# Graph attention followed by top-2 routed experts, residual and layer normalisation

A Trainium2 kernel in raw Bass, and a series of changes to it. Each change is traced through the code, then its result is given.

The kernel runs every graph through an attention phase whose steps are staggered over loop bodies k on Pool, ACT, PE and DVE, then scatters each token's rows into expert bins in HBM. An expert phase walks NT = 8G + 30 tiles of 128 rows: SP loads tokens and stores results, PE multiplies, and ACT and DVE finish each tile into the ring `y`. Pool gathers the two results of every token into `yy`, and DVE sums and normalises them per graph at the tile indices in `STATS`, `CENTRE` and `FINAL`, with ACT's square root at `ROOT` and SP's store at `STORE`. Graphs that do not fit inside the tile loop are finished behind it, the last one in two halves. Named semaphores with explicit counts order everything, and the buffers of `graph_only` give up their bytes to later allocations.

## The inputs

The reference program's inputs, by name, type and shape:

~~~text
x: float32 [16, 512, 128]
adj: int32 [16, 512, 512]
L0_gnn_W: float32 [128, 128]
L0_gnn_a_1: float32 [128, 1]
L0_gnn_a_2: float32 [128, 1]
L0_gnn_a_12: float32 [128, 128]
L0_gnn_W_1: float32 [128, 128]
L0_gnn_W_2: float32 [128, 128]
L0_ffn_gate_w: float32 [128, 16]
L0_ffn_gate_b: float32 [16]
L0_ffn_w1: float32 [16, 128, 256]
L0_ffn_b1: float32 [16, 256]
L0_ffn_w2: float32 [16, 256, 128]
L0_ffn_b2: float32 [16, 128]
L0_ffn_gamma: float32 [128]
L0_ffn_beta: float32 [128]
~~~

## The kernel

This version passes the check below. Parts that the changes do not touch are left out, as marked.

~~~python
from contextlib import ExitStack
import concourse.bass as bass
from concourse import mybir
F32 = mybir.dt.float32
BF16 = mybir.dt.bfloat16
I32 = mybir.dt.int32
U32 = mybir.dt.uint32
ALU = mybir.AluOpType
ACT = mybir.ActivationFunctionType
AX_X = mybir.AxisListType.X
P = 128
ALPHA = 0.2
NEG_INF = -9e15
EPS = 1e-5
def graph_attention_and_routed_experts(nc, x, adj, W, a_1, a_2, a_12, W_1, W_2, gate_w, gate_b, w1, b1, w2, b2,
                                       gamma, beta, out):
    G, N, D = x.shape
    TPG = N // P
    TILES = G * TPG
    TOK = G * N
    E, _, F = w1.shape
    FC = F // P
    K = 2
    assert D == P and N == 512 and FC == 2 and E == 16
    META = 1
    ROW = D + META
    TU = 16
    XS = 28
    YS = 16
    CH = 16
    BT = 4
    WS = 12
    NB = 8
    GROUPS = ((0, 10), (10, G))
    FULL = [(g1 - g0) * N * K // P for g0, g1 in GROUPS]
    REAL = [f + E - 1 for f in FULL]
    NT = sum(REAL)
    PLACES = [f + E for f in FULL]
    XT = sum(PLACES)
    SQ = 32
    XC = [-(-p // SQ) for p in PLACES]
    assert XT % TU == 0 and PLACES[0] % TU == 0
    TURNS = XT // TU
    BATCHES = -(-NT // BT)
    PER = 8
    SG = 3
    SD = 23
    YB = 6
    AB = 2
    VB = 4
    RB = 4
    PARTS = 3
    LAST_PARTS = ((0, 2), (2, 4))
    BURST = 4
    bins = [nc.dram_tensor(f"expert_bins_{u}", (sum(PLACES[:u + 1]) * P, ROW), F32, kind="Internal").ap()
            for u in range(2)]
    results = nc.dram_tensor("expert_results", (XT * P, D), F32, kind="Internal").ap()
    bias_parts = nc.dram_tensor("bias_parts", (PARTS, E, D), BF16, kind="Internal").ap()
    with ExitStack() as ctx:
        def sb(name, shape, dt=F32):
            return ctx.enter_context(nc.sbuf_tensor(name, shape, dt))
        def sem(name):
            return ctx.enter_context(nc.semaphore(name))
        bank = [ctx.enter_context(nc.psum_tensor(f"bank{i}", [P, 512], F32)) for i in range(8)]
# ... lines 65 to 76 left out
        WT = sb("WT", [P, D])
# ... lines 78 to 100 left out
        with ExitStack() as graph_only:
            adj_sb = graph_only.enter_context(nc.sbuf_tensor("adj_sb", [P, TPG, N], I32))
            no_edge = graph_only.enter_context(nc.sbuf_tensor("no_edge", [P, TPG, N], BF16))
            relu4 = graph_only.enter_context(nc.sbuf_tensor("relu4", [P, 2, N], F32))
            prob = graph_only.enter_context(nc.sbuf_tensor("prob", [P, TPG, N], F32))
            vh = graph_only.enter_context(nc.sbuf_tensor("vh", [P, 2, TPG, 2 * D], F32))
            z = graph_only.enter_context(nc.sbuf_tensor("z", [P, TPG, D], F32))
            z_exp = graph_only.enter_context(nc.sbuf_tensor("z_exp", [P, TPG, D], F32))
# ... lines 109 to 111 left out
        feat = sb("feat", [P, TPG, D])
        featT = sb("featT", [P, 2, N])
        qT = sb("qT", [P, 2, N])
        probT = sb("probT", [P, TPG, N])
        rinv = sb("rinv", [P, TPG])
        bn = sb("bn", [P, 2 * TPG, 6])
        mv = sb("mv", [P, 2 * TPG, 2])
        var_eps = sb("var_eps", [P, 2 * TPG])
        rstd = sb("rstd", [P, 2 * TPG])
        feat_shift = sb("feat_shift", [P, TPG])
        row_out = sb("row_out", [P, RB, K, TPG, ROW])
        slots = sb("slots", [P, G, TPG, K], U32)
        x2T = sb("x2T", [P, N])
        logit = sb("logit", [P, TPG, E])
        top = sb("top", [P, TPG, 8])
        top_no = sb("top_no", [P, TPG, 8], U32)
        onehot = sb("onehot", [P, TPG * K, E])
        member = sb("member", [P, TPG, E], BF16)
        over = sb("over", [P, G + 1, E])
# ... lines 131 to 184 left out
        s_blank, s_blank_bins = sem("blank_rows_made"), [[sem(f"bins_blanked_{u}_{c}") for c in range(PLACES[u] // CH)] for u in range(2)]
        s_blank_results = sem("unused_place_blanked")
        s_xg = [sem(f"tokens_loaded_{u}") for u in range(XS // BT)]
        s_tx, s_xgt = sem("xgT_done"), sem("xgT_copied")
        s_mm1, s_hr = sem("hidden_done"), sem("hidden_relu_made")
        s_w1 = sem("expert_w1_copied")
        s_mm2, s_y = sem("expert_out_done"), sem("expert_out_made")
        s_st = [sem(f"results_stored_{u}") for u in range(SG)]
        s_place = sem("places_made")
        s_gap, s_gtanh = sem("gap_made"), sem("gate_tanh_made")
        s_yy = [sem(f"results_loaded_{u}") for u in range(YB)]
        s_fvar = sem("final_var_made")
        s_sum, s_fs, s_beta = sem("tokens_summed"), sem("final_stats"), sem("beta_added")
        s_centred, s_fmv, s_frs, s_fo = sem("final_centred"), sem("final_mean_var"), sem("final_rstd"), sem("final_made")
        s_root, s_newton = sem("final_root_made"), sem("final_rstd_steps")
        s_out = sem("out_stored")
        s_b2, s_cut, s_parts = sem("b2_loaded"), sem("b2_cut_steps"), sem("b2_parts_stored")
        s_cleared, s_b2_sum = sem("b2_sum_cleared"), sem("b2_parts_loaded")
        s_yy_late, s_half_out = sem("late_results_loaded"), sem("last_half_made")
        s_settled = {name: sem(f"waited_{name}") for name in ("Pool", "DVE")}
        def wait_for(eng, s, value):
            if not isinstance(value, int) or value > 0:
                eng.wait_ge(s, value)
        def settle(eng):
            eng.sem_inc(s_settled[eng.engine.name], 1)
        def tiles_of(array, k):
            return array[:, k * TPG:(k + 1) * TPG] if isinstance(k, int) else array[:, bass.ds(k * TPG, TPG)]
        def xg_of(k):
            return x_sb[:, k * TPG:(k + 1) * TPG, :] if isinstance(k, int) else x_sb[:, bass.ds(k * TPG, TPG), :]
        def tile_at(array, k, i):
            t = k * TPG + i
            return array[:, bass.ds(t, 1)] if not isinstance(t, int) else array[:, t:t + 1]
        class Steps:
            def __init__(self, eng, s, turn, each, done=0):
                self.eng, self.s, self.turn, self.each, self.n = eng, s, turn, each, done
            def did(self, ins):
                ins.then_inc(self.s, 1)
                self.n += 1
            def wait(self):
                self.eng.wait_ge(self.s, self.turn * self.each + self.n)
            def end(self):
                assert self.n == self.each, (self.n, self.each)
        def turns(body, after=3):
            for k in range(-2, G + after):
                body(k, k % 2, k // 2)
        def has(k, back):
            return not isinstance(k, int) or 0 <= k - back < G
# ... lines 232 to 240 left out
            def __init__(self, eng, table, high):
                self.eng, self.table, self.high = eng, table, high
                self.held = {}
# ... lines 244 to 251 left out
            def of(self, t):
                self.fetch(t // TU)
                return self.held[t // TU][0][t % TU]
            def ahead(self, t):
                if t % TU == TU // 2:
                    self.fetch(t // TU + 1)
        LAG = 3
        def pos(t):
            return t if t < REAL[0] else t - REAL[0] + PLACES[0]
        STATS = {g: 46 + 10 * g for g in range(G - 2)}
        CENTRE = {g: n + 1 for g, n in STATS.items()}
        FINAL = {g: n + 5 for g, n in STATS.items()}
        ROOT = {g: n + 7 for g, n in STATS.items()}
        STORE = {g: n + 28 for g, n in STATS.items()}
        def graph_at(t, where):
            found = [g for g, n in where.items() if n == t]
            return found[0] if found else None
        def begun(where, end):
            return sum(n < end for n in where.values())
        def group_of(t):
            u = 0 if t < REAL[0] else 1
            return (t - REAL[0] * u + 1) // PER + u * (REAL[0] // PER + 1)
        def last_tile(g):
            u = 0 if g < GROUPS[0][1] else 1
            return min(8 * (g - GROUPS[u][0] + 1) + E - 1, REAL[u]) - 1 + REAL[0] * u
        def tiles_for_gather(g, n):
            paced = last_tile(0) + 1 + (g * TPG * K + n) // BURST * (BURST + 1)
            return min(max(last_tile(g) + 1, paced), NT)
        def last_group(g):
            return group_of(last_tile(g))
        def chunks_used(u, g):
            def upto(n):
                return -(-min(8 * n + E - 1, REAL[u]) // CH) if n else 0
            n = g - GROUPS[u][0]
            return range(upto(n), upto(n + 1))
        TOKEN_BANKS, HIDDEN_BANKS, OUT_BANKS = (4, 5), (0, 1, 2, 3), (6, 7)
        ONE_OUT = 5
        def batch(b):
            return range(BT * b, min(BT * b + BT, NT))
        def loads(b):
            u = REAL[0]
            parts = (range(BT * b, min(BT * b + BT, u)), range(max(BT * b, u), batch(b)[-1] + 1))
            return [r for r in parts if len(r)]
        def loaded(eng, b):
            ring = XS // BT
            eng.wait_ge(s_xg[b % ring], 16 * sum(len(loads(c)) for c in range(b % ring, b + 1, ring)))
        def y_slot(t):
            return (pos(t) + 1) % YS
        def slot_user(t):
            return max((o for o in range(t) if pos(o) <= pos(t) - YS), default=-1)
        def stored_as(t):
            f = 0 if t < REAL[0] else REAL[0]
            return range(t, min(t + 2, f + REAL[f > 0])) if (t - f) % 2 else range(f, f + 1) if t == f else None
        def stored(eng, q):
            done = [t for t in range(NT) if stored_as(t) and group_of(t) <= q and group_of(t) % SG == q % SG]
            eng.wait_ge(s_st[q % SG], 16 * len(done))
        def pairs(b):
            return range(2 * b, 2 * b + len(batch(b)) // 2)
        def tokens_bank(b):
            return TOKEN_BANKS[b % 2]
        def hidden_bank(p):
            return HIDDEN_BANKS[p % 4]
        def out_bank(b):
            return OUT_BANKS[0] if b < ONE_OUT else OUT_BANKS[(b - ONE_OUT + 1) % 2]
        def out_user(b):
            return b - 1 if b < ONE_OUT else -1 if b == ONE_OUT else b - 2
        def xT_of(t):
            return bank[tokens_bank(t // BT)][:, t % BT * P:(t % BT + 1) * P]
        def hidden_of(t, c):
            o = t % 2 * F + c * P
            return bank[hidden_bank(t // 2)][:, o:o + P]
        def out_psum(t):
            return bank[out_bank(t // BT)][:, t % BT * D:(t % BT + 1) * D]
        def sums_of(g):
            return acc[:, g % AB, :]
        LATE = 5
        SPLIT_AT = 9
        CUTS = 5
        GATE_STEPS, SLOT_STEPS = 3, 6
        def bin_wait(eng, g):
            if g >= 0:
                eng.wait_ge(s_bin[g % RB], 16 * K * TPG * (g // RB + 1))
        block = ctx.enter_context(nc.Block())
        @block.sync
        def _(sp):
            x_v = x.rearrange("g (i p) d -> g p i d", p=P)
            adj_v = adj.rearrange("g (i p) j -> g p i j", p=P)
            def bcast(v, n):
                return v.rearrange("(a n) -> a n", a=1).to_broadcast((P, n))
            def load_x(g):
                sp.dma_start(xg_of(g), x_v[g]).then_inc(s_x[g % 3], 16)
            def load_adj(g):
                wait_for(sp, s_mask, g)
                sp.dma_start(adj_sb[:, :, :], adj_v[g]).then_inc(s_adj, 16)
            def blank(u, c):
                at = (c * CH + (PLACES[0] if u else 0)) * P
                sp.dma_start(bins[u][at:at + CH * P, :].rearrange("(p t) r -> p t r", p=P),
                             xg[:, 0:CH, :]).then_inc(s_blank_bins[u][c], 16)
# ... lines 350 to 360 left out
            for g in range(1, G):
# ... lines 362 to 368 left out
                if g == 2:
                    sp.dma_start(b1_rows[:, :], b1.rearrange("e (c p) -> (e c) p", p=P)).then_inc(s_late, 16)
                    sp.dma_start(gamma_all[:, :], bcast(gamma, D)).then_inc(s_late, 16)
                    sp.dma_start(beta_all[:, :], bcast(beta, D)).then_inc(s_late, 16)
                if g == 4:
# ... lines 374 to 389 left out
            def store(g):
                sp.wait_ge(s_fo, g + 1)
                sp.dma_start(out_v[g], xg_of(g)).then_inc(s_out, 16)
            def load_tokens(b):
                for r in loads(b):
                    u = 0 if r[0] < REAL[0] else 1
                    if r[0] in (0, REAL[0]):
                        for g in range(GROUPS[u][1] - RB, GROUPS[u][1]):
                            bin_wait(sp, g)
                    wait_for(sp, s_y, r[-1] - XS + 1)
                    v = r[0] % XS
                    sp.dma_start(xg[:, v:v + len(r), :],
                                 bins[u][pos(r[0]) * P:(pos(r[-1]) + 1) * P, :].rearrange("(t p) r -> p t r", p=P)).then_inc(
                        s_xg[r[0] // BT % (XS // BT)], 16)
            def store_results(t):
                r = stored_as(t)
                if r:
                    sp.wait_ge(s_y, r[-1] + 1)
                    v = y_slot(t)
                    sp.dma_start(results[pos(t) * P:(pos(r[-1]) + 1) * P, :].rearrange("(t p) d -> p t d", p=P),
                                 y[:, v:v + len(r), :]).then_inc(s_st[group_of(t) % SG], 16)
            for n in range(NT + SD):
                if n < NT and n % BT == 0:
                    load_tokens(n // BT)
                if n >= SD:
                    store_results(n - SD)
                if graph_at(n, STORE) is not None:
                    store(graph_at(n, STORE))
            for g in range(begun(STORE, NT + SD), G - 1):
                store(g)
            for c, (i0, i1) in enumerate(LAST_PARTS):
                sp.wait_ge(s_half_out, c + 1)
                sp.dma_start(out_v[G - 1][:, i0:i1, :], xg_of(G - 1)[:, i0:i1, :]).then_inc(s_out, 16)
            sp.wait_ge(s_out, 16 * (G + 1))
        @block.gpsimd
        def _(pool):
            nc.gpsimd.memset(ident[:, :], 0.0)
            nc.gpsimd.memset(before_bf[:, :], 1.0)
            nc.gpsimd.memset(ones_bf[:, :], 1.0)
            nc.gpsimd.memset(ones[:, :], 1.0)
            nc.gpsimd.memset(half[:, :], -0.5).then_inc(s_early, 1)
            pool.wait_ge(s_early, 1)
            nc.gpsimd.affine_select(ident[:, :], ident[:, :], [[-1, P]], ALU.not_equal, 1.0, base=0,
                                    channel_multiplier=1)
            nc.gpsimd.affine_select(before_bf[:, :], before_bf[:, :], [[1, P]], ALU.is_gt, 0.0, base=0,
                                    channel_multiplier=-1).then_inc(s_early, 1)
            pool.wait_ge(s_early, 2)
            nc.gpsimd.tensor_copy(ident_bf[:, :], ident[:, :])
            nc.gpsimd.iota(expert_no[:, :], [[1, E]], base=0, channel_multiplier=0,
# ... lines 439 to 443 left out
            last.then_inc(s_const, 1)
            def rstds(o, n, made, done):
                pool.wait_ge(made, n)
                settle(pool)
                nc.gpsimd.tensor_scalar(var_eps[:, o:o + TPG], mv[:, o:o + TPG, 1:2].rearrange("p a b -> p (a b)"), EPS,
                                        None, ALU.add).then_inc(s_pow[o // TPG], 1)
                pool.wait_ge(s_pow[o // TPG], n)
                if o == 0:
                    wait_for(pool, s_feat, n - 1)
                nc.gpsimd.tensor_tensor(rstd[:, o:o + TPG], var_eps[:, o:o + TPG], half[:, o:o + TPG],
                                        ALU.pow).then_inc(done, 1)
            def scatter_row(g, i, j):
                r = g % RB
                u = 0 if g < GROUPS[0][1] else 1
                if i == 0 and j == 0:
                    for c in chunks_used(u, g):
                        pool.wait_ge(s_blank_bins[u][c], 16)
                nc.gpsimd.indirect_dma_start(bins[u], bass.IndirectOffsetOnAxis(ap=slots[:, g, i, j:j + 1], axis=0),
                                             row_out[:, r, j, i, :], None).then_inc(s_bin[r], 16)
            def after_masked(k, i):
                if has(k, 0):
                    pool.wait_ge(s_em, k * TPG + i + 1)
            def after_prob(k, n):
                if has(k, 0):
                    pool.wait_ge(s_exp, k * TPG + n)
            def body(k, b, h):
                if k == 1:
                    nc.gpsimd.memset(b2_sum[:, :], 0.0).then_inc(s_cleared, 1)
                if k == G + 1:
                    rstds(TPG, k - 1, s_mv2, s_rs2)
                if has(k, 4):
                    pool.wait_ge(s_slot, k - 3)
                    pool.wait_ge(s_row_out, k - 3)
                    settle(pool)
                    scatter_row(k - 4, 0, 0)
                    after_masked(k, 0)
                    scatter_row(k - 4, 0, 1)
                    after_prob(k, 1)
                    scatter_row(k - 4, 1, 0)
                    after_masked(k, 1)
                    scatter_row(k - 4, 1, 1)
                if has(k, -2):
                    rstds(0, k + 3, s_mv1, s_rs1)
                if has(k, 4):
                    scatter_row(k - 4, 2, 0)
                if has(k, 2) and k <= G:
                    rstds(TPG, k - 1, s_mv2, s_rs2)
                if has(k, 4):
                    after_masked(k, 2)
                    scatter_row(k - 4, 2, 1)
                    after_masked(k, 3)
                    scatter_row(k - 4, 3, 0)
                    after_prob(k, 3)
                    scatter_row(k - 4, 3, 1)
            turns(body, 4)
            def gather_results(g):
                b, q = g % YB, last_group(g)
                for old in range(last_group(g - 1) + 1 if g else 0, q + 1):
                    stored(pool, old)
                wait_for(pool, s_sum, g - YB + 1)
                rows = (pos(max(t for t in range(NT) if group_of(t) == q)) + 1) * P
                for i in range(TPG):
                    for j in range(K):
                        pool.wait_ge(s_y, tiles_for_gather(g, i * K + j))
                        done = s_yy_late if g == G - 1 and i >= LAST_PARTS[1][0] else s_yy[b]
                        nc.gpsimd.indirect_dma_start(yy[:, b, i, j * D:(j + 1) * D], None, results[0:rows, :],
                                                     bass.IndirectOffsetOnAxis(ap=slots[:, g, i, j:j + 1],
                                                                               axis=0)).then_inc(done, 16)
            pool.wait_ge(s_blank_results, 16)
            for g in range(G):
                gather_results(g)
        @block.scalar
        def _(act):
            act.dma_start(W_sb[:, :], W).then_inc(s_first_w, 16)
            act.dma_start(a12_sb[:, :], a_12).then_inc(s_first_w, 16)
            act.preload_act_table(ACT.Exp)
            act.dma_start(W21[:, 0:D], W_2).then_inc(s_gnn_w, 16)
            act.dma_start(W21[:, D:2 * D], W_1).then_inc(s_gnn_w, 16)
            def copied(ins):
                ins.then_inc(s_wt_sb, 1)
# ... lines 524 to 530 left out
            def pt_copy(g, i):
                n = g * TPG + i
                act.wait_ge(s_pt, n + 1)
                wait_for(act, s_pv, n + 1 - TPG)
                nc.scalar.copy(probT[:, i, :], bank[2 + i % 2][:, :]).then_inc(s_pto if i % 2 else s_pte, 1)
            def relu(k, i):
                act.wait_ge(s_s, k * TPG + i + 1)
                nc.scalar.activation(relu4[:, i % 2, :], bank[i % 2][:, :], ACT.Relu, scale=4.0).then_inc(s_relu, 1)
            def exps(k, i):
                act.wait_ge(s_em, k * TPG + i + 1)
                nc.scalar.activation(prob[:, i, :], prob[:, i, :], ACT.Exp, bias=row_min[:, i:i + 1], scale=-1.0,
                                     accum_out=tile_at(row_sum, k, i)).then_inc(s_exp, 1)
            def elu_exp(g):
                act.wait_ge(s_z, g + 1)
                nc.scalar.activation(z_exp[:, :, :], z[:, :, :], ACT.Exp).then_inc(s_e, 1)
            def rows_copy(g):
                act.wait_ge(s_x2t, g + 1)
                nc.scalar.copy(x2T[:, :], bank[7][:, :]).then_inc(s_x2t_sb, 1)
# ... lines 549 to 555 left out
            def features_copy(g, b):
                act.wait_ge(s_ft, g + 1)
                nc.scalar.activation(featT[:, b, :], bank[4][:, :], ACT.Identity, bias=ones[:, 0:1]).then_inc(s_ft_sb, 1)
# ... lines 559 to 563 left out
            def rows_out(g):
                act.wait_ge(s_x2n, g + 1)
                nc.scalar.copy(row_out[:, g % RB, 1, :, 0:D], row_out[:, g % RB, 0, :, 0:D]).then_inc(s_row_out, 1)
# ... lines 567 to 580 left out
            def body(k, b, h):
                if has(k, 0):
                    relu(k, 0)
                if has(k, 1):
                    pt_copy(k - 1, 0)
                if has(k, 0):
                    relu(k, 1)
                    exps(k, 0)
                if has(k, 3):
                    rows_copy(k - 3)
                if has(k, 1):
                    pt_copy(k - 1, 1)
                if has(k, 0):
                    products_copy(k, b)
                if has(k, 1):
                    pt_copy(k - 1, 2)
                    pt_copy(k - 1, 3)
                if has(k, 2):
                    elu_exp(k - 2)
                if has(k, 0):
                    exps(k, 1)
                    relu(k, 2)
                if has(k, -1):
                    features_copy(k + 1, 1 - b)
                if has(k, 3):
                    gate_weights(k - 3)
                    rows_out(k - 3)
                if has(k, 0):
                    relu(k, 3)
                if has(k, 0):
                    exps(k, 3)
                if has(k, -1):
                    queries_copy(k + 1, 1 - b)
                if has(k, 0):
                    exps(k, 2)
                if has(k, -2):
                    features(k + 2)
# ... lines 618 to 636 left out
            def final_root_of(g):
                act.wait_ge(s_fvar, g + 1)
                nc.scalar.activation(final_root[:, g % VB, :], final_var[:, g % VB, :], ACT.Sqrt).then_inc(s_root, 1)
            g = G - 1
            pt_copy(g, 0)
# ... lines 642 to 666 left out
                if b == 3:
                    rows_copy(g)
                if b == 4:
                    gate_weights(g)
                    rows_out(g)
                    act.preload_act_table(ACT.Sqrt)
                for t in batch(b):
                    if graph_at(t, ROOT) is not None:
                        final_root_of(graph_at(t, ROOT))
            for g in range(begun(ROOT, NT), G - 1):
                final_root_of(g)
            for c, (i0, i1) in enumerate(LAST_PARTS):
                v = (G - 1) % VB
                act.wait_ge(s_fvar, G + c)
                nc.scalar.activation(final_root[:, v, i0:i1], final_var[:, v, i0:i1], ACT.Sqrt).then_inc(s_root, 1)
        @block.tensor
        def _(pe):
            mm = nc.tensor.matmul
            def keep_warm(n):
                for _ in range(n):
                    mm(bank[7][:, 0:P], ident[:, :], ident[:, :], start=True, stop=True)
            pe.wait_ge(s_const, 1)
            keep_warm(3)
            pe.wait_ge(s_first_w, 16 * 4)
# ... lines 691 to 702 left out
            def prob_transposes(g, i):
                pe.wait_ge(s_exp, g * TPG + i + 1)
                wait_for(pe, s_pto if i % 2 else s_pte, g * 2 + i // 2)
                for c in range(TPG):
                    last = nc.tensor.transpose(bank[2 + i % 2][:, c * P:(c + 1) * P], prob[:, i, c * P:(c + 1) * P],
                                               ident[:, :])
                last.then_inc(s_pt, 1)
            def scores(k, b, i):
                if i == 0:
                    pe.wait_ge(s_mask, k + 1)
                    pe.wait_ge(s_qt_sb, k + 1)
                wait_for(pe, s_em, k * TPG + i - 1)
                mm(bank[i % 2][:, :], ident_bf[:, :], no_edge[:, i, :], start=True, stop=False)
                mm(bank[i % 2][:, :], qT[:, b, i * P:(i + 1) * P], featT[:, b, :], start=False, stop=True).then_inc(s_s, 1)
            def values(g, b, i):
                if i == 0:
                    wait_for(pe, s_z, g)
                    pe.wait_ge(s_hv_sb, 2 * g + 2)
                pe.wait_ge(s_pto if i % 2 else s_pte, g * 2 + i // 2 + 1)
                for c in range(TPG):
                    last = mm(bank[6][:, i * P:(i + 1) * P], probT[:, i, c * P:(c + 1) * P], vh[:, b, c, 0:D],
                              start=(c == 0), stop=(c == TPG - 1))
                last.then_inc(s_pv, 1)
            def ranks(g):
                pe.wait_ge(s_member, g + 1)
                for a in range(TPG + 1):
                    o = bank[7][:, E * (a + 1):E * (a + 2)]
                    for c in range(a):
                        last = mm(o, ones_bf[:, :], member[:, c, :], start=(c == 0), stop=(a == TPG and c == a - 1))
                    if a < TPG:
                        last = mm(o, before_bf[:, :], member[:, a, :], start=(a == 0), stop=True)
                last.then_inc(s_rank, 1)
            def features_products(k, b):
                pe.wait_ge(s_ft_sb, k + 1)
# ... lines 737 to 750 left out
            def logits(g):
# ... lines 752 to 754 left out
                for c in range(TPG):
                    last = mm(bank[7][:, E * (c + 1):E * (c + 2)], x2T[:, c * P:(c + 1) * P], gate_sb[:, :],
                              start=True, stop=True)
                last.then_inc(s_logit, 1)
            def features_transposes(g):
                pe.wait_ge(s_feat, g + 1)
# ... lines 761 to 768 left out
            def query_sums():
                pe.wait_ge(s_M, 3)
                mm(bank[0][:, 0:1], M_sb[:, :], ones[:, 0:1], start=True, stop=True).then_inc(s_wt, 1)
            def body(k, b, h):
                if has(k, 1):
                    prob_transposes(k - 1, 0)
                if has(k, 0):
                    scores(k, b, 0)
                if has(k, 1):
                    prob_transposes(k - 1, 1)
                if has(k, 0):
                    scores(k, b, 1)
                if has(k, 3):
                    rows_transposes(k - 3)
                if has(k, 0):
                    features_products(k, b)
                if has(k, 3):
                    logits(k - 3)
                if has(k, 1):
                    prob_transposes(k - 1, 2)
                    prob_transposes(k - 1, 3)
                    values(k - 1, 1 - b, 0)
                if has(k, 0):
                    scores(k, b, 2)
                if has(k, -1):
                    features_transposes(k + 1)
                if k == -1:
                    query_sums()
                    keep_warm(3)
                if has(k, 3):
                    ranks(k - 3)
                if has(k, 0):
                    scores(k, b, 3)
                if has(k, 1):
                    values(k - 1, 1 - b, 1)
                if has(k, -1):
                    queries(k + 1, 1 - b)
                if k == -1:
                    keep_warm(3)
                if k == G - 1:
                    pe.wait_ge(s_late, 16 * LATE)
                    pe.wait_ge(s_hv_sb, 2 * G)
                    nc.tensor.transpose(bank[5][:, 0:E * FC], b1_rows[:, :], ident[0:E * FC, 0:E * FC]).then_inc(s_b1, 1)
                if has(k, 1):
                    values(k - 1, 1 - b, 2)
                    values(k - 1, 1 - b, 3)
# ... lines 815 to 891 left out
        def _(dve):
            V = nc.vector
            def xt(k, i):
                t = k * TPG + i
                return x_sb[:, t, :] if isinstance(t, int) else x_sb[:, bass.ds(t, 1), :].rearrange("p a d -> p (a d)")
# ... lines 897 to 918 left out
            def inverse_sums(g):
                dve.wait_ge(s_exp, (g + 1) * TPG)
                V.reciprocal(rinv[:, :], tiles_of(row_sum, g)).then_inc(s_rinv, 1)
# ... lines 922 to 969 left out
            def first_stats(g):
                dve.wait_ge(s_x[g % 3], 16 * (g // 3 + 1))
                stats(g, 0, s_bn1, s_mv1)
# ... lines 973 to 985 left out
            def body(k, b, h):
                if k == -2:
                    first_stats(0)
                    feature_shift(0)
                    query_weights()
                    query_bias()
                    return
                if k == -1:
                    first_stats(1)
                    mask(0)
                    feature_shift(1)
                    return
                if k == SPLIT_AT:
                    bias_cut()
                if has(k, 0):
                    scores(k, 0)
                if has(k, 2):
                    elu_parts(k - 2, b)
                if has(k, 0):
                    scores(k, 1)
                if has(k, -2):
                    first_stats(k + 2)
                if k == GROUPS[0][1] + 3:
                    tile_table(0)
                if has(k, 3):
                    gate(k - 3)
                if has(k, 2):
                    elu_sum(k - 2)
                    stats(k - 2, TPG, s_bn2, s_mv2)
                if has(k, 1):
                    inverse_sums(k - 1)
                if has(k, 0):
                    scores(k, 2)
                    scores(k, 3)
                if has(k, -2):
                    feature_shift(k + 2)
                if has(k, -1):
                    mask(k + 1)
                if has(k, 3):
                    slot(k - 3)
                if has(k, 2) and k < G:
                    rows(k - 2)
                if k == G - 2:
                    dve.wait_ge(s_late, 16 * LATE)
                    dve.wait_ge(s_tab_done, 1)
                    experts.fetch(0)
                if k == G - 1:
                    for t in range(4):
                        weights_copy(t)
                    dve.wait_ge(s_b1, 1)
                    V.tensor_copy(b1_cols[:, :], bank[5][:, 0:E * FC]).then_inc(s_b1_cols, 1)
# ... lines 1037 to 1067 left out
                def each(a):
                    return a.rearrange("p (a e) -> p a e", a=1).to_broadcast((P, TPG, E))
# ... lines 1070 to 1106 left out
            def tile_table(u):
# ... lines 1108 to 1116 left out
                tb.did(V.tensor_reduce(segment[u][:, :, 0:1].rearrange("p a b -> p (a b)"), passed[u][:, :, :], AX_X, ALU.add))
                tb.wait()
                tb.did(V.transpose(segment_row[u][:, :], segment[u][:, :, :].rearrange("p a b -> p (a b)")))
                tb.wait()
                tb.did(V.tensor_copy(segment_i[0:1, at:at + PLACES[u]], segment_row[u][0:1, 0:PLACES[u]]))
                tb.wait()
                V.tensor_scalar(expert_i[0:1, at:at + PLACES[u]], segment_i[0:1, at:at + PLACES[u]], E - 1, None,
                                ALU.bitwise_and).then_inc(s_tab_done, 1)
# ... lines 1125 to 1142 left out
            def add_beta(g):
                V.scalar_tensor_tensor(out=xg_of(g), in0=xg_of(g), scalar=-1.0,
                                       in1=beta_all[:, :].rearrange("p (a d) -> p a d", a=1).to_broadcast((P, TPG, D)),
                                       op0=ALU.add, op1=ALU.add).then_inc(s_beta, 1)
            def out_of(t):
                v = t % XS
# ... lines 1149 to 1152 left out
                V.scalar_tensor_tensor(out=y[:, y_slot(t), :], in0=out_psum(t), scalar=xg[:, v, D:D + 1], in1=xg[:, v, 0:D],
                                       op0=ALU.mult, op1=ALU.add).then_inc(s_y, 1)
            def final_stats(g):
                dve.wait_ge(s_yy[g % YB], 16 * TPG * K * (g // YB + 1))
                wait_for(dve, s_fo, g - AB + 1)
                V.tensor_tensor(sums_of(g).rearrange("p (a d) -> p a d", a=TPG), yy[:, g % YB, :, 0:D], yy[:, g % YB, :, D:2 * D],
                                ALU.add).then_inc(s_sum, 1)
                dve.wait_ge(s_sum, g + 1)
                for i in range(TPG):
                    r = V.bn_stats(bn[:, i, :], sums_of(g)[:, i * P:(i + 1) * P])
                r.then_inc(s_fs, 1)
            def final_variance(g):
                dve.wait_ge(s_fs, g + 1)
                for i in range(TPG):
                    r = V.bn_aggr(final_mv[:, g % VB, i, :], bn[:, i, :])
                r.then_inc(s_fmv, 1)
            def variance_eps(g):
                dve.wait_ge(s_fmv, g + 1)
                V.tensor_scalar(final_var[:, g % VB, :], final_mv[:, g % VB, :, 1:2].rearrange("p a b -> p (a b)"), K * K * EPS,
                                None, ALU.add).then_inc(s_fvar, 1)
            def centre(g):
                for i in range(TPG):
                    o = sums_of(g)[:, i * P:(i + 1) * P]
                    r = V.scalar_tensor_tensor(out=o, in0=o, scalar=final_mv[:, g % VB, i, 0:1], in1=gamma_all[:, :],
                                               op0=ALU.subtract, op1=ALU.mult)
                r.then_inc(s_centred, 1)
            def final_sum(g):
                dve.wait_ge(s_frs, g + 1)
                dve.wait_ge(s_centred, g + 1)
                dve.wait_ge(s_beta, g + 1)
                for i in range(TPG):
                    r = V.scalar_tensor_tensor(out=xt(g, i), in0=sums_of(g)[:, i * P:(i + 1) * P],
                                               scalar=final_rstd[:, g % VB, i:i + 1], in1=xt(g, i), op0=ALU.mult, op1=ALU.add)
                r.then_inc(s_fo, 1)
            def final_newton(g):
                n = Steps(dve, s_newton, g, 3)
                v = g % VB
                dve.wait_ge(s_root, g + 1)
                n.did(V.reciprocal(final_rstd[:, v, :], final_root[:, v, :]))
                n.wait()
                n.did(V.scalar_tensor_tensor(out=final_half[:, v, :], in0=final_rstd[:, v, :], scalar=-0.5,
                                             in1=final_rstd[:, v, :], op0=ALU.mult, op1=ALU.mult))
                n.wait()
                n.did(V.tensor_tensor(final_half[:, v, :], final_half[:, v, :], final_var[:, v, :], ALU.mult))
                n.wait()
                V.scalar_tensor_tensor(out=final_rstd[:, v, :], in0=final_half[:, v, :], scalar=1.5,
                                       in1=final_rstd[:, v, :], op0=ALU.add, op1=ALU.mult).then_inc(s_frs, 1)
                n.end()
            g = G - 1
# ... lines 1202 to 1231 left out
                if graph_at(t, STATS) is not None:
                    final_stats(graph_at(t, STATS))
                    final_variance(graph_at(t, STATS))
                    variance_eps(graph_at(t, STATS))
                if graph_at(t, CENTRE) is not None:
                    centre(graph_at(t, CENTRE))
                if graph_at(t, FINAL) is not None:
                    final_newton(graph_at(t, FINAL))
                    final_sum(graph_at(t, FINAL))
            def last_part(c, i0, i1):
                g = G - 1
                b, v, m = g % YB, g % VB, i1 - i0
                if c == 0:
                    dve.wait_ge(s_fo, g)
                    dve.wait_ge(s_yy[b], 16 * TPG * K * (g // YB) + 16 * i1 * K)
                else:
                    dve.wait_ge(s_yy_late, 16 * m * K)
                whole = sums_of(g)[:, i0 * P:i1 * P]
                V.tensor_tensor(whole.rearrange("p (a d) -> p a d", a=m), yy[:, b, i0:i1, 0:D], yy[:, b, i0:i1, D:2 * D],
                                ALU.add).then_inc(s_sum, 1)
                dve.wait_ge(s_sum, g + 1 + c)
                for i in range(i0, i1):
                    r = V.bn_stats(bn[:, i, :], sums_of(g)[:, i * P:(i + 1) * P])
                r.then_inc(s_fs, 1)
                dve.wait_ge(s_fs, g + 1 + c)
                for i in range(i0, i1):
                    r = V.bn_aggr(final_mv[:, v, i, :], bn[:, i, :])
                r.then_inc(s_fmv, 1)
                dve.wait_ge(s_fmv, g + 1 + c)
                V.tensor_scalar(final_var[:, v, i0:i1], final_mv[:, v, i0:i1, 1:2].rearrange("p a b -> p (a b)"), K * K * EPS,
                                None, ALU.add).then_inc(s_fvar, 1)
                for i in range(i0, i1):
                    o = sums_of(g)[:, i * P:(i + 1) * P]
                    r = V.scalar_tensor_tensor(out=o, in0=o, scalar=final_mv[:, v, i, 0:1], in1=gamma_all[:, :],
                                               op0=ALU.subtract, op1=ALU.mult)
                r.then_inc(s_centred, 1)
                n = Steps(dve, s_newton, g + c, 3)
                dve.wait_ge(s_root, g + 1 + c)
                n.did(V.reciprocal(final_rstd[:, v, i0:i1], final_root[:, v, i0:i1]))
                n.wait()
                n.did(V.scalar_tensor_tensor(out=final_half[:, v, i0:i1], in0=final_rstd[:, v, i0:i1], scalar=-0.5,
                                             in1=final_rstd[:, v, i0:i1], op0=ALU.mult, op1=ALU.mult))
                n.wait()
                n.did(V.tensor_tensor(final_half[:, v, i0:i1], final_half[:, v, i0:i1], final_var[:, v, i0:i1], ALU.mult))
                n.wait()
                V.scalar_tensor_tensor(out=final_rstd[:, v, i0:i1], in0=final_half[:, v, i0:i1], scalar=1.5,
                                       in1=final_rstd[:, v, i0:i1], op0=ALU.add, op1=ALU.mult).then_inc(s_frs, 1)
                n.end()
                dve.wait_ge(s_frs, g + 1 + c)
                dve.wait_ge(s_centred, g + 1 + c)
                dve.wait_ge(s_beta, g + 1)
                for i in range(i0, i1):
                    r = V.scalar_tensor_tensor(out=xt(g, i), in0=sums_of(g)[:, i * P:(i + 1) * P],
                                               scalar=final_rstd[:, v, i:i + 1], in1=xt(g, i), op0=ALU.mult, op1=ALU.add)
                r.then_inc(s_half_out, 1)
            first, centred, ended = begun(STATS, NT), begun(CENTRE, NT), begun(FINAL, NT)
            for g in range(ended, G - 1):
                if g >= first:
                    final_stats(g)
                    final_variance(g)
                    variance_eps(g)
                if g >= centred:
                    centre(g)
                final_newton(g)
                final_sum(g)
            for c, part in enumerate(LAST_PARTS):
                last_part(c, *part)
_INS = ["x", "adj", "L0_gnn_W", "L0_gnn_a_1", "L0_gnn_a_2", "L0_gnn_a_12", "L0_gnn_W_1", "L0_gnn_W_2", "L0_ffn_gate_w",
        "L0_ffn_gate_b", "L0_ffn_w1", "L0_ffn_b1", "L0_ffn_w2", "L0_ffn_b2", "L0_ffn_gamma", "L0_ffn_beta"]
def kernel(**inputs):
    import numpy as _np
    import concourse.bacc as _bacc
    from concourse import mybir as _mybir
    from concourse.bass_utils import run_bass_kernel_spmd as _run
    nc = _bacc.Bacc("TRN2", target_bir_lowering=False, num_devices=1)
    arrays, args = {}, []
    for name in _INS:
        a = _np.ascontiguousarray(inputs[name])
        arrays[f"in_{name}_dram"] = a
        args.append(nc.dram_tensor(f"in_{name}_dram", a.shape, _mybir.dt.from_np(a.dtype), kind="ExternalInput").ap())
    out = nc.dram_tensor("out_0_dram", arrays["in_x_dram"].shape, _mybir.dt.float32, kind="ExternalOutput").ap()
    graph_attention_and_routed_experts(nc, *args, out)
    r = _run(nc, [arrays], core_ids=[0])
    return r.results[0]["out_0_dram"]
~~~

## The check

Each version is built for the chip and then run in the instruction-level simulator with its race detector on. The run must end, and the outputs must be finite and agree with the reference within bounds. A version can fail by a data race (a PSUM bank conflict among them), a semaphore race, a deadlock, NaN or inf, wrong values, a read of memory that it has not written, or a refusal by the build. The simulator fills memory that was never written with NaN and refuses most reads of bytes that still belong to an earlier tile.

## Change 1, to the kernel above

~~~diff
--- before.py
+++ after.py
@@ -51,7 +51,7 @@
     RB = 4
     PARTS = 3
     LAST_PARTS = ((0, 2), (2, 4))
-    BURST = 4
+    PAUSE_BEHIND, PAUSE, PAUSED = (0, 1), 280, 11
     bins = [nc.dram_tensor(f"expert_bins_{u}", (sum(PLACES[:u + 1]) * P, ROW), F32, kind="Internal").ap()
             for u in range(2)]
     results = nc.dram_tensor("expert_results", (XT * P, D), F32, kind="Internal").ap()
@@ -118,6 +118,7 @@
         mv = sb("mv", [P, 2 * TPG, 2])
         var_eps = sb("var_eps", [P, 2 * TPG])
         rstd = sb("rstd", [P, 2 * TPG])
+        idle_sb = sb("idle", [P, PAUSE], BF16)
         feat_shift = sb("feat_shift", [P, TPG])
         row_out = sb("row_out", [P, RB, K, TPG, ROW])
         slots = sb("slots", [P, G, TPG, K], U32)
@@ -191,6 +192,7 @@
         s_mm2, s_y = sem("expert_out_done"), sem("expert_out_made")
         s_st = [sem(f"results_stored_{u}") for u in range(SG)]
         s_place = sem("places_made")
+        s_pause = sem("pauses_over")
         s_gap, s_gtanh = sem("gap_made"), sem("gate_tanh_made")
         s_yy = [sem(f"results_loaded_{u}") for u in range(YB)]
         s_fvar = sem("final_var_made")
@@ -258,7 +260,7 @@
         LAG = 3
         def pos(t):
             return t if t < REAL[0] else t - REAL[0] + PLACES[0]
-        STATS = {g: 46 + 10 * g for g in range(G - 2)}
+        STATS = {g: 48 + 12 * g for g in range(G - 2)}
         CENTRE = {g: n + 1 for g, n in STATS.items()}
         FINAL = {g: n + 5 for g, n in STATS.items()}
         ROOT = {g: n + 7 for g, n in STATS.items()}
@@ -274,9 +276,6 @@
         def last_tile(g):
             u = 0 if g < GROUPS[0][1] else 1
             return min(8 * (g - GROUPS[u][0] + 1) + E - 1, REAL[u]) - 1 + REAL[0] * u
-        def tiles_for_gather(g, n):
-            paced = last_tile(0) + 1 + (g * TPG * K + n) // BURST * (BURST + 1)
-            return min(max(last_tile(g) + 1, paced), NT)
         def last_group(g):
             return group_of(last_tile(g))
         def chunks_used(u, g):
@@ -460,6 +459,16 @@
                         pool.wait_ge(s_blank_bins[u][c], 16)
                 nc.gpsimd.indirect_dma_start(bins[u], bass.IndirectOffsetOnAxis(ap=slots[:, g, i, j:j + 1], axis=0),
                                              row_out[:, r, j, i, :], None).then_inc(s_bin[r], 16)
+                if g >= G - 4:
+                    if g == G - 4 and i == 0 and j == 0:
+                        pool.wait_ge(s_mask, G)
+                    pause(j)
+            pauses = [0]
+            def pause(j):
+                if j in PAUSE_BEHIND:
+                    wait_for(pool, s_pause, pauses[0])
+                    nc.gpsimd.memset(idle_sb[:, :], 0.0).then_inc(s_pause, 1)
+                    pauses[0] += 1
             def after_masked(k, i):
                 if has(k, 0):
                     pool.wait_ge(s_em, k * TPG + i + 1)
@@ -504,11 +513,13 @@
                 rows = (pos(max(t for t in range(NT) if group_of(t) == q)) + 1) * P
                 for i in range(TPG):
                     for j in range(K):
-                        pool.wait_ge(s_y, tiles_for_gather(g, i * K + j))
+                        pool.wait_ge(s_y, min(last_tile(g) + 1 + i * K + j, NT))
                         done = s_yy_late if g == G - 1 and i >= LAST_PARTS[1][0] else s_yy[b]
                         nc.gpsimd.indirect_dma_start(yy[:, b, i, j * D:(j + 1) * D], None, results[0:rows, :],
                                                      bass.IndirectOffsetOnAxis(ap=slots[:, g, i, j:j + 1],
                                                                                axis=0)).then_inc(done, 16)
+                        if g < PAUSED:
+                            pause(j)
             pool.wait_ge(s_blank_results, 16)
             for g in range(G):
                 gather_results(g)
~~~

The change replaces the `BURST` pacing of the result gathers with per-gather `s_y` counts and Pool memsets of a new `idle_sb`, and spaces `STATS` twelve tiles apart. Two things are to be checked: whether no wait for `s_y`, `s_yy`, `s_root` or `s_fo` depends on a tile behind it under the new `STATS`, and whether the memsets of `idle_sb` are ordered by `s_pause` and touch no live buffer.

`final_stats(g)` stands at tile 48 + 12g and waits for eight gathers. The last of them asks `s_y` for `last_tile(g) + 8`: 8g + 30 for graphs 0 to 9 and 8g + 45 beyond, at least 18 tiles below DVE's index. The kernel above asks 10g + 28 at tile 46 + 10g, a distance of 18, so no gather reaches further. `ROOT`, 55 + 12g, ends the batch that holds `FINAL`, 53 + 12g; above, for even g, DVE already waits one batch ahead of the root's. SP reaches `store(g)` 23 steps past `FINAL`, with tokens through tile 79 + 12g requested. Each wait points backwards.

There are 32 memsets behind scatters and 88 behind gathers. Each waits for `s_pause` to equal the number before it, then adds one. `sb` keeps `idle_sb` in `ctx` to the end. It is allocated after `feat`, `featT` and `probT`, which follow the release of `graph_only` yet serve the graph loop beside its buffers, so it lies past the reused bytes and nothing else touches it.

Verdict: it passes the check.

Result: the version passed the check.

## Change 2, on top of change 1

~~~diff
--- before.py
+++ after.py
@@ -460,8 +460,6 @@
                 nc.gpsimd.indirect_dma_start(bins[u], bass.IndirectOffsetOnAxis(ap=slots[:, g, i, j:j + 1], axis=0),
                                              row_out[:, r, j, i, :], None).then_inc(s_bin[r], 16)
                 if g >= G - 4:
-                    if g == G - 4 and i == 0 and j == 0:
-                        pool.wait_ge(s_mask, G)
                     pause(j)
             pauses = [0]
             def pause(j):
@@ -518,8 +516,6 @@
                         nc.gpsimd.indirect_dma_start(yy[:, b, i, j * D:(j + 1) * D], None, results[0:rows, :],
                                                      bass.IndirectOffsetOnAxis(ap=slots[:, g, i, j:j + 1],
                                                                                axis=0)).then_inc(done, 16)
-                        if g < PAUSED:
-                            pause(j)
             pool.wait_ge(s_blank_results, 16)
             for g in range(G):
                 gather_results(g)
~~~

The change drops Pool's `s_mask` wait ahead of the scatter pauses and removes the pauses between result gathers. Two things are to be checked: whether the memsets of `idle_sb` touch nothing that the `s_mask` wait protected, and whether the waits for `s_y`, `s_st` and `s_sum` alone order each gather after the stores to `results` and the reads of `yy`.

The scatter pauses start in Pool's body G and write only `idle_sb`, 280 BF16 or 560 bytes a partition. `s_mask` counts DVE's `mask` calls, which concern `adj_sb`. `idle_sb` is held by `ctx` and allocated behind `feat`, `featT` and `probT`; these follow the release of `graph_only` and are used beside its buffers, so `idle_sb` lies past the released bytes. The memsets touch nothing that the wait guarded, and 32 of them remain, each behind the one before through `s_pause`.

In `gather_results(g)`, `stored(pool, old)` has by then run for every group up to q and asks `s_st` for 16 per store DMA, the full count that the Trainium skill's DMA page requires before data has landed. `rows` ends with group q's last tile. `s_sum` must reach g - 5, raised by the very `tensor_tensor` of `final_stats(g - 6)` that reads slot g % 6 of `yy`. The removed memsets raised only `s_pause`, which Pool alone waits for, so both orders stand without them.

Verdict: it passes the check.

Result: the version passed the check.

## Change 3, to the kernel above

This one passes the check and is taken as given; a later change starts from it.

~~~diff
--- before.py
+++ after.py
@@ -417,9 +417,10 @@
                     store(graph_at(n, STORE))
             for g in range(begun(STORE, NT + SD), G - 1):
                 store(g)
-            for c, (i0, i1) in enumerate(LAST_PARTS):
-                sp.wait_ge(s_half_out, c + 1)
-                sp.dma_start(out_v[G - 1][:, i0:i1, :], xg_of(G - 1)[:, i0:i1, :]).then_inc(s_out, 16)
+            for h in range(2):
+                sp.wait_ge(s_half_out, h + 1)
+                sp.dma_start(out_v[G - 1][:, 2 * h:2 * h + 2, :],
+                             xg_of(G - 1)[:, 2 * h:2 * h + 2, :]).then_inc(s_out, 16)
             sp.wait_ge(s_out, 16 * (G + 1))
         @block.gpsimd
         def _(pool):
~~~

## Change 4, on top of change 1

~~~diff
--- before.py
+++ after.py
@@ -51,7 +51,7 @@
     RB = 4
     PARTS = 3
     LAST_PARTS = ((0, 2), (2, 4))
-    PAUSE_BEHIND, PAUSE, PAUSED = (0, 1), 280, 11
+    PAUSE_BEHIND, PAUSE, PAUSED = (1,), 480, 11
     bins = [nc.dram_tensor(f"expert_bins_{u}", (sum(PLACES[:u + 1]) * P, ROW), F32, kind="Internal").ap()
             for u in range(2)]
     results = nc.dram_tensor("expert_results", (XT * P, D), F32, kind="Internal").ap()
@@ -460,8 +460,6 @@
                 nc.gpsimd.indirect_dma_start(bins[u], bass.IndirectOffsetOnAxis(ap=slots[:, g, i, j:j + 1], axis=0),
                                              row_out[:, r, j, i, :], None).then_inc(s_bin[r], 16)
                 if g >= G - 4:
-                    if g == G - 4 and i == 0 and j == 0:
-                        pool.wait_ge(s_mask, G)
                     pause(j)
             pauses = [0]
             def pause(j):
@@ -472,9 +470,9 @@
             def after_masked(k, i):
                 if has(k, 0):
                     pool.wait_ge(s_em, k * TPG + i + 1)
-            def after_prob(k, n):
-                if has(k, 0):
-                    pool.wait_ge(s_exp, k * TPG + n)
+            def after_step(k, s):
+                if has(k, 0):
+                    pool.wait_ge(s, k - 2)
             def body(k, b, h):
                 if k == 1:
                     nc.gpsimd.memset(b2_sum[:, :], 0.0).then_inc(s_cleared, 1)
@@ -487,22 +485,22 @@
                     scatter_row(k - 4, 0, 0)
                     after_masked(k, 0)
                     scatter_row(k - 4, 0, 1)
-                    after_prob(k, 1)
+                    after_masked(k, 1)
                     scatter_row(k - 4, 1, 0)
-                    after_masked(k, 1)
+                    after_step(k, s_logit)
                     scatter_row(k - 4, 1, 1)
                 if has(k, -2):
                     rstds(0, k + 3, s_mv1, s_rs1)
                 if has(k, 4):
                     scatter_row(k - 4, 2, 0)
+                    after_step(k, s_member)
+                    scatter_row(k - 4, 2, 1)
+                    after_step(k, s_rank)
+                    scatter_row(k - 4, 3, 0)
                 if has(k, 2) and k <= G:
                     rstds(TPG, k - 1, s_mv2, s_rs2)
                 if has(k, 4):
-                    after_masked(k, 2)
-                    scatter_row(k - 4, 2, 1)
                     after_masked(k, 3)
-                    scatter_row(k - 4, 3, 0)
-                    after_prob(k, 3)
                     scatter_row(k - 4, 3, 1)
             turns(body, 4)
             def gather_results(g):
~~~

The change pauses only behind `j == 1` with a longer memset, drops the `s_mask` wait, and paces scatters on `s_em`, `s_logit`, `s_member` and `s_rank`, with `rstds` for the second statistics later. Two things are to be checked: whether no engine needs a later Pool step before reaching the counts in `after_step`, and whether `idle_sb` shares no bytes with a live buffer.

In Pool's body k the new waits ask `s_logit`, `s_member` and `s_rank` for k - 2, the counts of graph k - 3. PE runs `logits(k - 3)` and `ranks(k - 3)`, and DVE `gate(k - 3)`, in their bodies k. DVE called `rows(k - 3)` in body k - 1, when Pool ran `rstds(TPG, k - 2, ...)`. Behind the first of these waits Pool still owes `rstds(0, k + 3, ...)` and `rstds(TPG, k - 1, ...)`. The first serves ACT's `features(k + 2)`, far behind `rows_copy(k - 3)`; PE's `features_transposes(k + 1)` uses features from ACT's body k - 1. The second serves DVE's `rows(k - 2)`, behind `slot(k - 3)`. `after_masked(k, 3)` concerns `scores(k, 3)`, which DVE calls ahead of both. No count needs a later Pool step.

`idle_sb` is 480 BF16, 960 bytes, held by `ctx`. It follows `feat`, `featT` and `probT`, which come after the release of `graph_only` and work beside its buffers, so it lies past the released bytes. Its 60 memsets are chained by `s_pause`.

Verdict: it passes the check.

Result: the version passed the check.

## Change 5, on top of change 3

~~~diff
--- before.py
+++ after.py
@@ -506,7 +506,7 @@
                 for i in range(TPG):
                     for j in range(K):
                         pool.wait_ge(s_y, tiles_for_gather(g, i * K + j))
-                        done = s_yy_late if g == G - 1 and i >= LAST_PARTS[1][0] else s_yy[b]
+                        done = s_yy_late if g == G - 1 and i >= 2 else s_yy[b]
                         nc.gpsimd.indirect_dma_start(yy[:, b, i, j * D:(j + 1) * D], None, results[0:rows, :],
                                                      bass.IndirectOffsetOnAxis(ap=slots[:, g, i, j:j + 1],
                                                                                axis=0)).then_inc(done, 16)
@@ -674,12 +674,8 @@
                 for t in batch(b):
                     if graph_at(t, ROOT) is not None:
                         final_root_of(graph_at(t, ROOT))
-            for g in range(begun(ROOT, NT), G - 1):
+            for g in range(begun(ROOT, NT), G):
                 final_root_of(g)
-            for c, (i0, i1) in enumerate(LAST_PARTS):
-                v = (G - 1) % VB
-                act.wait_ge(s_fvar, G + c)
-                nc.scalar.activation(final_root[:, v, i0:i1], final_var[:, v, i0:i1], ACT.Sqrt).then_inc(s_root, 1)
         @block.tensor
         def _(pe):
             mm = nc.tensor.matmul
@@ -1239,52 +1235,32 @@
                 if graph_at(t, FINAL) is not None:
                     final_newton(graph_at(t, FINAL))
                     final_sum(graph_at(t, FINAL))
-            def last_part(c, i0, i1):
+            def last_stats():
                 g = G - 1
-                b, v, m = g % YB, g % VB, i1 - i0
-                if c == 0:
-                    dve.wait_ge(s_fo, g)
-                    dve.wait_ge(s_yy[b], 16 * TPG * K * (g // YB) + 16 * i1 * K)
-                else:
-                    dve.wait_ge(s_yy_late, 16 * m * K)
-                whole = sums_of(g)[:, i0 * P:i1 * P]
-                V.tensor_tensor(whole.rearrange("p (a d) -> p a d", a=m), yy[:, b, i0:i1, 0:D], yy[:, b, i0:i1, D:2 * D],
-                                ALU.add).then_inc(s_sum, 1)
-                dve.wait_ge(s_sum, g + 1 + c)
-                for i in range(i0, i1):
-                    r = V.bn_stats(bn[:, i, :], sums_of(g)[:, i * P:(i + 1) * P])
+                b = g % YB
+                dve.wait_ge(s_fo, g)
+                for h in range(2):
+                    if h == 0:
+                        dve.wait_ge(s_yy[b], 16 * TPG * K * (g // YB) + 16 * 2 * K)
+                    else:
+                        dve.wait_ge(s_yy_late, 16 * 2 * K)
+                    V.tensor_tensor(sums_of(g)[:, 2 * h * P:(2 * h + 2) * P].rearrange("p (a d) -> p a d", a=2),
+                                    yy[:, b, 2 * h:2 * h + 2, 0:D], yy[:, b, 2 * h:2 * h + 2, D:2 * D],
+                                    ALU.add).then_inc(s_sum, 1)
+                    dve.wait_ge(s_sum, g + 1 + h)
+                    for i in range(2 * h, 2 * h + 2):
+                        r = V.bn_stats(bn[:, i, :], sums_of(g)[:, i * P:(i + 1) * P])
                 r.then_inc(s_fs, 1)
-                dve.wait_ge(s_fs, g + 1 + c)
-                for i in range(i0, i1):
-                    r = V.bn_aggr(final_mv[:, v, i, :], bn[:, i, :])
-                r.then_inc(s_fmv, 1)
-                dve.wait_ge(s_fmv, g + 1 + c)
-                V.tensor_scalar(final_var[:, v, i0:i1], final_mv[:, v, i0:i1, 1:2].rearrange("p a b -> p (a b)"), K * K * EPS,
-                                None, ALU.add).then_inc(s_fvar, 1)
-                for i in range(i0, i1):
-                    o = sums_of(g)[:, i * P:(i + 1) * P]
-                    r = V.scalar_tensor_tensor(out=o, in0=o, scalar=final_mv[:, v, i, 0:1], in1=gamma_all[:, :],
-                                               op0=ALU.subtract, op1=ALU.mult)
-                r.then_inc(s_centred, 1)
-                n = Steps(dve, s_newton, g + c, 3)
-                dve.wait_ge(s_root, g + 1 + c)
-                n.did(V.reciprocal(final_rstd[:, v, i0:i1], final_root[:, v, i0:i1]))
-                n.wait()
-                n.did(V.scalar_tensor_tensor(out=final_half[:, v, i0:i1], in0=final_rstd[:, v, i0:i1], scalar=-0.5,
-                                             in1=final_rstd[:, v, i0:i1], op0=ALU.mult, op1=ALU.mult))
-                n.wait()
-                n.did(V.tensor_tensor(final_half[:, v, i0:i1], final_half[:, v, i0:i1], final_var[:, v, i0:i1], ALU.mult))
-                n.wait()
-                V.scalar_tensor_tensor(out=final_rstd[:, v, i0:i1], in0=final_half[:, v, i0:i1], scalar=1.5,
-                                       in1=final_rstd[:, v, i0:i1], op0=ALU.add, op1=ALU.mult).then_inc(s_frs, 1)
-                n.end()
-                dve.wait_ge(s_frs, g + 1 + c)
-                dve.wait_ge(s_centred, g + 1 + c)
+            def last_sum():
+                g = G - 1
+                dve.wait_ge(s_frs, g + 1)
+                dve.wait_ge(s_centred, g + 1)
                 dve.wait_ge(s_beta, g + 1)
-                for i in range(i0, i1):
+                for i in range(TPG):
                     r = V.scalar_tensor_tensor(out=xt(g, i), in0=sums_of(g)[:, i * P:(i + 1) * P],
-                                               scalar=final_rstd[:, v, i:i + 1], in1=xt(g, i), op0=ALU.mult, op1=ALU.add)
-                r.then_inc(s_half_out, 1)
+                                               scalar=final_rstd[:, g % VB, i:i + 1], in1=xt(g, i), op0=ALU.mult, op1=ALU.add)
+                    if i % 2:
+                        r.then_inc(s_half_out, 1)
             first, centred, ended = begun(STATS, NT), begun(CENTRE, NT), begun(FINAL, NT)
             for g in range(ended, G - 1):
                 if g >= first:
@@ -1295,8 +1271,12 @@
                     centre(g)
                 final_newton(g)
                 final_sum(g)
-            for c, part in enumerate(LAST_PARTS):
-                last_part(c, *part)
+            last_stats()
+            final_variance(G - 1)
+            variance_eps(G - 1)
+            centre(G - 1)
+            final_newton(G - 1)
+            last_sum()
 _INS = ["x", "adj", "L0_gnn_W", "L0_gnn_a_1", "L0_gnn_a_2", "L0_gnn_a_12", "L0_gnn_W_1", "L0_gnn_W_2", "L0_ffn_gate_w",
         "L0_ffn_gate_b", "L0_ffn_w1", "L0_ffn_b1", "L0_ffn_w2", "L0_ffn_b2", "L0_ffn_gamma", "L0_ffn_beta"]
 def kernel(**inputs):
~~~

The change replaces the two-part finish of the last graph by `last_stats`, the shared per-graph steps on all four tiles, and `last_sum`. Two things are to be checked: whether `s_fs`, `s_fmv`, `s_fvar`, `s_root`, `s_newton` and `s_frs` reach the counts waited for with one pass instead of two, and whether each `s_half_out` increment follows the tiles that its store reads.

Graphs 0 to G - 2 leave `s_sum`, `s_fs`, `s_fmv`, `s_fvar`, `s_root` and `s_frs` at G - 1 and `s_newton` at 3(G - 1). `last_stats` adds to `s_sum` twice and waits for G, then G + 1. Its `r.then_inc(s_fs, 1)` stands behind the `h` loop, so `s_fs` becomes G, which `final_variance(G - 1)` waits for. One increment each brings `s_fmv` and `s_fvar` to G. ACT's `range(begun(ROOT, NT), G)` now includes `final_root_of(G - 1)`, which waits for that G and raises `s_root` to G for `final_newton(G - 1)`. Its `Steps` begin at 3(G - 1), and `s_frs` and `s_centred` reach the G that `last_sum` asks for.

Gathers of tiles 0 and 1 raise `s_yy[b]` by 64 and those of tiles 2 and 3 raise `s_yy_late` by 64, the amounts waited for. `last_sum` increments `s_half_out` where `i % 2` is 1, on tiles 1 and 3. SP stores 0:2 behind count 1 and 2:4 behind count 2, so each half is written first.

Verdict: it passes the check.

Result: the version passed the check.

## Change 6, on top of change 1

~~~diff
--- before.py
+++ after.py
@@ -460,8 +460,6 @@
                 nc.gpsimd.indirect_dma_start(bins[u], bass.IndirectOffsetOnAxis(ap=slots[:, g, i, j:j + 1], axis=0),
                                              row_out[:, r, j, i, :], None).then_inc(s_bin[r], 16)
                 if g >= G - 4:
-                    if g == G - 4 and i == 0 and j == 0:
-                        pool.wait_ge(s_mask, G)
                     pause(j)
             pauses = [0]
             def pause(j):
~~~

The change removes Pool's wait for `s_mask` to reach `G` before the first scatter pause and leaves the rest as it was. Two things are to be checked: whether `idle_sb` shares no bytes with `adj_sb` or any other buffer in use during the pauses, and whether `s_pause` alone orders each memset of `idle_sb` after the one before.

`s_mask` counts DVE's `mask` calls, whose input is `adj_sb`. The pauses write only `idle_sb`, 280 BF16 or 560 bytes a partition, which `sb` enters in `ctx` and so keeps to the end. It is allocated after `graph_only` closes, and behind `feat`, `featT`, `qT` and `probT`. Those four serve the graph loop beside the buffers of `graph_only`, so the released bytes were passed before `idle_sb` got its place.

Pool's body G, where the first pause stands, also opens with `pool.wait_ge(s_slot, k - 3)`. DVE calls `slot(G - 4)` in body G - 1, one body behind `mask(G - 1)`, so the removed wait added no order that Pool lacks.

`pause` reads `pauses[0]`, waits for `s_pause` to reach it, issues a memset that adds one, and then adds one to `pauses[0]`. Over 32 scatter pauses and 88 gather pauses, memset n starts only when n earlier ones have completed. Pool is the only writer of `idle_sb` and no line reads it, so these counts suffice.

Verdict: it passes the check.

Result: the version passed the check.
